# A change to a kernel

A Trainium2 kernel in raw Bass. Each change is traced through the code before it is run; then its result is given, and at the end why.

## The inputs

From the reference program:

~~~python
kernel_name = 'mk_xattn_ffn_d1_seqx_r4_72a2ea'
~~~

The reference program's inputs, by name, type and shape:

~~~text
x: float32 [32, 128, 256]
ctx_1024: float32 [32, 128, 256]
L0_xattn_igate_kernel: float32 [768, 4]
L0_xattn_igate_bias: float32 [4]
L0_xattn_fgate_kernel: float32 [768, 4]
L0_xattn_fgate_bias: float32 [4]
L0_xattn_outnorm_scale: float32 [256]
L0_ffn_router_w: float32 [8, 256]
L0_ffn_w1: float32 [8, 256, 1024]
L0_ffn_w2: float32 [8, 1024, 256]
~~~

## The kernel

This version passes the check below. Parts that the changes do not touch are left out, as marked.

~~~python
from contextlib import ExitStack
import numpy as np
import concourse.bass as bass
from concourse import mybir
ALU = mybir.AluOpType
ACT = mybir.ActivationFunctionType
AX = mybir.AxisListType
F32, F16, BF16, I32 = mybir.dt.float32, mybir.dt.float16, mybir.dt.bfloat16, mybir.dt.int32
P = 128
NB, S, D = 32, 128, 256
NH, DH = 4, 64
NE, HID = 8, 1024
G = 4
NG = NB // G
NT = NB * S
CK = D // P
MK = HID // P
R = G * NH
GC = 2 * NH
ROW = D + 4
REGION = NT + P
RING = 3
VW = DH + 2
WIDE = 128
TILES = 2 * NT // P + NE - 1
OUT = 2 * RING
SPARE = NE * REGION
PIECES = 2
WSCALE = 16.0
W1, W2 = CK * HID, MK * D
EPS = 1e-5
NEG = -1e30
# ... lines 33 to 39 stand in the diff
C_CEN = C_TRI + P
C_W8 = C_CEN + P
C_EBASE = C_W8 + NE
C_THR = C_EBASE + NE
C_TILE = C_THR + NB + 1
C_TOK = C_TILE + TILES
C_LA = C_TOK + NB
C_LB = C_LA + 1
C_MM = C_LB + 1
C_RA = C_MM + 1
C_RB = C_RA + 1
C_F32 = C_RB + NH
B_IDENT = 0
B_MASK = B_IDENT + P
B_TRI = B_MASK + NH * P
B_ONES = B_TRI + P
B_BASE = B_ONES + P
C_BF = B_BASE + NE
def after(eng, sem, value):
    if isinstance(value, int) and value <= 0:
        return
    eng.wait_ge(sem, value)
def apart(eng, sem):
    eng.sem_inc(sem, 1)
def build(nc, x, ctx_t, gate_w_in, gate_b_in, gamma, rw_t, w1, w2, cf, cb, pad_rows, out):
    with ExitStack() as stack:
        def sb(name, shape, dt=F32):
            return stack.enter_context(nc.sbuf_tensor(name, shape, dt))
        def ps(name, shape, dt=F32):
            return stack.enter_context(nc.psum_tensor(name, shape, dt))
        def sem(name):
            return stack.enter_context(nc.semaphore(name))
        rows = nc.dram_tensor("rows", (SPARE + P, ROW), F32, kind="Internal").ap()
        wsplit = nc.dram_tensor("wsplit", (NE, P, 2 * (W1 + W2)), F16, kind="Internal").ap()
        cst = sb("cst", [P, C_F32])
        cbf = sb("cbf", [P, C_BF], BF16)
        ident = cst[:, C_IDENT:C_IDENT + P]
        tri = cst[:, C_TRI:C_TRI + P]
        tri_h = cbf[:, B_TRI:B_TRI + P].bitcast(F16)
        ones_h = cbf[:, B_ONES:B_ONES + P].bitcast(F16)
        base_h = cbf[:, B_BASE:B_BASE + NE].bitcast(F16)
        pad = sb("pad", [P, ROW])
        gate_all = sb("gate_all", [P, 2 * CK * GC + WIDE])
        gate_w = gate_all[:, 0:3 * CK * GC].rearrange("p (j n) -> p j n", j=3 * CK)
        gate_b = sb("gate_b", [P, G, GC])
        gam = sb("gam", [P, D])
        rw_all = sb("rw_all", [P, CK * NE + WIDE])
        rwT = rw_all[:, 0:CK * NE].rearrange("p (j n) -> p j n", j=CK)
        mhalf = sb("mhalf", [P, R])
        xa = sb("xa", [P, NB, D])
        kT = [sb(f"kT{p}", [P, G, CK, P]) for p in range(3)]
        vt_all = [sb(f"vt{p}", [P, R * VW + WIDE - VW]) for p in range(2)]
        vt = [v[:, 0:R * VW].rearrange("p (b h d) -> p b h d", b=G, h=NH) for v in vt_all]
        st1 = sb("st1", [P, G, 6])
        mv1 = sb("mv1", [P, G, 2])
        ve1 = sb("ve1", [P, G])
        rs1 = sb("rs1", [P, G])
        nm1 = sb("nm1", [P, G])
        xn = sb("xn", [P, G, D])
        qT = [sb(f"qT{p}", [P, G, CK, P]) for p in range(2)]
        gsb = sb("gsb", [P, G, GC])
        ga = sb("ga", [P, G, NH])
        ge = sb("ge", [P, G, NH])
        gl_ = sb("gl_", [P, G, NH])
        lf = sb("lf", [P, G, NH])
        csb = sb("csb", [P, G, NH])
        at = sb("at", [P, G, 32])
        ms = sb("ms", [P, P])
        lA = sb("lA", [P, P])
        rM = sb("rM", [P, NH, P])
        mm_ = sb("mm", [P, G, NH])
        en = [sb(f"en{p}", [P, R]) for p in range(2)]
        dt_ = [sb(f"dt{i}", [P, 2, 512]) for i in range(2)]
        ct = [sb(f"ct{i}", [P, 2, 512]) for i in range(2)]
        u = sb("u", [P, R, VW])
        sq = sb("sq", [P, R, DH])
        ss = sb("ss", [P, R])
        n0 = sb("n0", [P, R])
        n1 = sb("n1", [P, R])
        n2 = sb("n2", [P, R])
# ... lines 120 to 161 left out
        LEN = max(j1 - j0 for j0, j1 in STAGES.values())
        le, lw = (sb(f"tile_order{i}", [P, LEN, NE]) for i in range(2))
        idr = sb("idr", [P, TILES])
        etab = sb("etab", [P, TILES])
        ekey = sb("ekey", [P, TILES])
        adr = sb("adr", [P, TILES])
        ad2 = sb("ad2", [P, TILES])
        tab = sb("tab", [P, 3, TILES], I32)
# ... lines 170 to 235 left out
        s_kq = sem("kq_ready")
        s_ct = sem("scores_ready")
        s_pv = sem("pv_ready")
# ... lines 239 to 241 left out
        s_n = sem("normaliser_steps")
# ... lines 243 to 247 left out
        s_tg = sem("head_gamma")
# ... lines 249 to 302 left out
        NN = 4
# ... lines 304 to 310 left out
        def quarters(T, part, lo, hi):
            n = 4 * BEATS.get(T, 0)
            q0 = 4 * first_beat(T)
            for q in range(q0 + n * lo // 32, q0 + n * hi // 32):
                i = q // 4
                part(q % 4, i, i % RING, i % OUT, i // RING)
        def rest(eng, part):
# ... lines 318 to 320 left out
            n = (TILES - 1 - U) // OUT
# ... lines 322 to 324 left out
            for i in range(U + OUT * n, TILES):
# ... lines 326 to 328 left out
        def _(sp):
            def load_x(g):
                sp.dma_start(xa[:, G * g:G * (g + 1), :], x[:, G * g:G * (g + 1), :]).then_inc(s_x[g], 16)
            def load_k(g):
                after(sp, s_kq, 2 * (g - 2))
# ... lines 334 to 379 left out
            def load_tiles(T):
                j0, j1 = STAGES[T]
                listed = T - 1
                sp.wait_ge(s_tab, 1 + sorted(STAGES).index(T))
                for p in range(2):
                    sp.wait_ge(s_sc[p], 16 * (2 * G * ((listed + 1 - p) // 2) + 1))
                if j1 == TILES:
# ... lines 387 to 400 left out
            def step(T, k, n, t, m, l):
                if k is not None and k > 1:
                    if T < min(STAGES):
                        load_k(k)
                    if k + 1 < NG and T < min(STAGES) - 1:
                        load_x(k + 1)
                    if T == min(STAGES) - 1:
# ... lines 408 to 413 left out
                if l is not None and T <= min(STAGES):
                    store_x1(l)
                if T - 1 in STAGES:
                    load_tiles(T - 1)
            groups(step)
            load_tiles(max(STAGES))
            sp.wait_ge(s_oa, 16 * TILES)
        @block.tensor
        def _(pe):
# ... lines 423 to 487 left out
            def scores(g, h):
# ... lines 489 to 501 left out
                mm.then_inc(s_kq, 1)
            def values(g, b):
# ... lines 504 to 523 left out
                mm.then_inc(s_pv, 1)
# ... lines 525 to 532 left out
            def logits(g):
# ... lines 534 to 540 left out
                after(pe, s_nc, sum(T < g + 2 for T in STAGES))
# ... lines 542 to 615 left out
            def part(s, i, k, o, it):
                prev = (i - 1, (k - 1) % RING, (o - 1) % OUT, it - (k == 0))
                if s == 0:
                    hidden(i, k, it, 0)
                    if not (isinstance(i, int) and i == TILES - 1):
# ... lines 621 to 627 left out
            def step(T, k, n, t, m, l):
# ... lines 629 to 672 left out
                if T in STAGES:
# ... lines 674 to 686 left out
            last = (TILES - 1, (TILES - 1) % RING, (TILES - 1) % OUT, (TILES - 1) // RING)
# ... lines 688 to 690 left out
        def _(act):
# ... lines 692 to 707 left out
            def turned(g, h):
                act.wait_ge(s_tq, 2 * g + h + 1)
                if h == 0:
                    after(act, s_kq, 2 * (g - 1))
# ... lines 712 to 728 left out
            def floor(g):
                act.wait_ge(s_mm, g + 1)
                after(act, s_n, NN * (g - 1))
# ... lines 732 to 738 left out
            def values(g, b):
                act.wait_ge(s_pv, 4 * g + b + 1)
# ... lines 741 to 748 left out
            def head_root(g):
                act.wait_ge(s_n, NN * (g + 1))
# ... lines 751 to 754 left out
            def centred(g, h):
                act.wait_ge(s_cen, 2 * g + h + 1)
                after(act, s_pv, 4 * (g - 1))
# ... lines 758 to 778 left out
            def load_kc(g):
                act.wait_ge(s_kq, 2 * (g - 2))
# ... lines 781 to 810 left out
            def step(T, k, n, t, m, l):
                if T in BEATS and first_beat(T) > 0 and (t is not None or l is not None):
                    act.preload_act_table_set("natural_log_exp_and_others")
                if k is not None and T >= min(STAGES):
                    load_kc(k)
                if l is not None and T > min(STAGES):
# ... lines 817 to 872 left out
                if T == max(STAGES):
# ... lines 874 to 889 left out
            cross(TILES - 1, (TILES - 1) % OUT)
        @block.vector
        def _(dve):
# ... lines 893 to 929 left out
            def head_norm(g):
# ... lines 931 to 933 left out
            def head_gamma(g):
# ... lines 935 to 937 left out
            def residual(g):
# ... lines 939 to 941 left out
            def scores(g, h, par):
                dve.wait_ge(s_kq, 2 * g + h + 1)
                dve.wait_ge(s_dt, 4 * g + 2 * h + 2)
                after(dve, s_pv, 4 * (g - 1) + 2 * h + 2)
# ... lines 946 to 998 left out
            def router(g, j):
# ... lines 1000 to 1075 left out
            def head_var(g, j):
                if j == 0:
                    dve.wait_ge(s_u, G * (g + 1))
                    dve.wait_ge(s_en, g + 1)
                    dve.scalar_tensor_tensor(n0[:, :], u[:, :, DH], -1.0, en[g % 2][:, :], ALU.mult, ALU.max
                                             ).then_inc(s_n, 1)
# ... lines 1082 to 1084 left out
                elif j == 2:
                    dve.wait_ge(s_n, NN * g + 1)
                    dve.tensor_tensor(n1[:, :], n0[:, :], u[:, :, DH], ALU.max).then_inc(s_n, 1)
                elif j == 3:
                    dve.wait_ge(s_n, NN * g + 2)
                    dve.scalar_tensor_tensor(n2[:, :], n1[:, :], 2e-6, n1[:, :], ALU.add, ALU.mult).then_inc(s_n, 1)
                elif j == 4:
                    dve.wait_ge(s_ss, g + 1)
                    dve.wait_ge(s_n, NN * g + 3)
                    after(dve, s_hrs, g)
                    dve.scalar_tensor_tensor(hv[:, :], ss[:, :], 1e-12, n2[:, :], ALU.add, ALU.add).then_inc(s_n, 1)
# ... lines 1096 to 1100 left out
            def listed(T):
                j0, j1 = STAGES[T]
                return j0, j1, j1 - j0, j1 == TILES, cst[:, C_TILE + j0:C_TILE + j1]
            def list_counts(T):
                j0, j1, n, last, q_b = listed(T)
                dve.wait_ge(s_cnt, 1 + sorted(STAGES).index(T))
# ... lines 1107 to 1109 left out
                dve.wait_ge(s_nc, 1 + sorted(STAGES).index(T))
# ... lines 1111 to 1135 left out
                link(dve.tensor_tensor(idr[:, f:j1], etab[:, f:j1], etab[:, f - RING:j1 - RING], ALU.not_equal))
                link(dve.tensor_copy(tab[:, 0, j0:j1], etab[:, j0:j1]))
                link(dve.tensor_copy(tab[:, 1, j0:j1], adr[:, j0:j1]))
                dve.tensor_copy(tab[:, 2, j0:j1], idr[:, j0:j1]).then_inc(s_tab, 1)
                if not last:
                    link(dve.tensor_scalar(mc[:, 1:NE + 1], ctl[:, :], float(n), None, ALU.min))
                    link(dve.tensor_tensor(taken[:, :], mc[:, 1:NE + 1], mc[:, 0:NE], ALU.subtract))
                    link(dve.tensor_tensor(done[:, 0:NE], done[:, 0:NE], taken[:, :], ALU.add))
                    link(dve.scalar_tensor_tensor(dd33[:, :], done[:, 1:NE + 1], float(REGION // P), done[:, 0:NE],
                                                  ALU.add, ALU.subtract))
            def copies(i, k, o):
                xp = TB[:, 0:CK * P].rearrange("p (j n) -> p j n", j=CK)
                dve.wait_ge(s_xtp, i + 1)
                after(dve, s_h, 2 * (i - RING + 1))
                dve.tensor_copy(xT[k][:, 0:CK, :], xp).then_inc(s_xth, 1)
                dve.wait_ge(s_xth, i + 1)
                dve.tensor_tensor(xT[k][:, CK:2 * CK, :], xp, xT[k][:, 0:CK, :], ALU.subtract).then_inc(s_xtc, 1)
                after(dve, s_yo, i - OUT + 1)
                after(dve, s_yc, i - OUT + 1)
                after(dve, s_cw, i)
                key_i = ekey[:, i:i + 1] if isinstance(i, int) else ekey[:, bass.ds(i, 1)]
                dve.tensor_scalar(cw0[:, :], xrow[k][:, D + 3:D + 4], key_i,
                                  xrow[k][:, D + 1:D + 2], ALU.is_equal, ALU.mult).then_inc(s_cw0, 1)
                dve.wait_ge(s_cw0, i + 1)
                after(dve, s_oa, 16 * (i - OUT + 1))
                dve.tensor_copy(dst[o][:, :], xrow[k][:, D:D + 1].bitcast(I32))
                dve.tensor_tensor(cw[o][:, :], cw0[:, :], xrow[k][:, D + 2:D + 3], ALU.add).then_inc(s_cw, 1)
            def low(i, o, a):
                dve.wait_ge(s_gf, 2 * i + a + 1)
                dve.wait_ge(s_gh, 2 * i + a + 1)
                after(dve, s_m2, 2 * i + a - 3)
                dve.tensor_tensor(gl[o % 2][a][:, :, :], gf[a].rearrange("p (m n) -> p m n", m=4),
                                  gh[o % 2][a][:, :, :], ALU.subtract).then_inc(s_glo, 1)
            def sum_up(i, o):
                dve.wait_ge(s_yc, i + 1)
                after(dve, s_oa, 16 * (i - OUT + 1))
                dve.scalar_tensor_tensor(yo[o], YB[o % 2][:, 0:D], cw[o][:, 0:1], yc, ALU.mult, ALU.add
                                         ).then_inc(s_yo, 1)
            def part(s, i, k, o, it):
                if s == 0:
                    low(i, o, 0)
                elif s == 1 and not (isinstance(i, int) and i == TILES - 1):
                    copies(i + 1, (k + 1) % RING, (o + 1) % OUT)
                elif s == 2:
                    low(i, o, 1)
                elif s == 3 and not (isinstance(i, int) and i == 0):
                    sum_up(i - 1, (o - 1) % OUT)
            x_stats(0)
            dve.memset(gate_all[:, 3 * CK * GC:], 0.0)
            dve.memset(rw_all[:, CK * NE:], 0.0)
            dve.memset(at[:, :, :], 0.0)
            dve.memset(done[:, :], 0.0)
            dve.memset(mc[:, :], 0.0)
            dve.memset(dd33[:, :], float(REGION // P))
            dve.wait_ge(s_gw, 16)
            dve.tensor_tensor(gate_w[:, CK:2 * CK, :], gate_w[:, CK:2 * CK, :], gate_w[:, 2 * CK:3 * CK, :], ALU.add
                              ).then_inc(s_gws, 1)
            x_moments(0)
            x_shift(0)
            x_stats(1)
            dve.wait_ge(s_cst, 16)
            dve.wait_ge(s_sml, N_SML)
            dve.wait_ge(s_cbf, 16)
            dve.tensor_copy(msk[0][:, 0, :], base_h).then_inc(s_gws, 1)
            dve.tensor_scalar(gam[:, :], gam[:, :], EPS ** -0.5, None, ALU.mult).then_inc(s_gws, 1)
            dve.wait_ge(s_gws, 3)
            def step(T, k, n, t, m, l):
                def if_k(f, *a):
                    if k is not None and k > 0:
                        f(k, *a)
                def if_n(f, *a):
                    if n is not None:
                        f(n, *a)
                def if_t(f, *a):
                    if t is not None:
                        f(t, *a)
                def if_m(f, *a):
                    if m is not None:
                        f(m, *a)
                def if_l(f, *a):
# ... lines 1216 to 1231 stand in the diff
                    if_m(x1_stats, 0)
                    if_l(router, 6)
                    if_m(x1_stats, 1)
                    if_l(router, 7)
                    if_m(x1_stats, 2)
                    if_l(router, 8)
                    if_m(x1_stats, 3)
                    if_l(router, 9)
                    if_m(x1_moments, 0)
                    if_n(gates_biased)
                    if_l(router, 10)
                    if_m(x1_moments, 1)
                    if_m(x1_moments, 2)
                    if_l(router, 11)
                    if_m(x1_moments, 3)
                    if_l(router, 12)
                    if_t(scores, 1, 0)
                    if_l(router, 13)
                    if_t(scores, 1, 1)
                    quarters(T, part, 0, 2)
                else:
                    for j in range(14):
                        if_l(router, j)
                    quarters(T, part, 0, 2)
                    if_m(head_norm)
                    quarters(T, part, 2, 3)
                    if_m(head_gamma)
                    quarters(T, part, 3, 4)
                    if_m(residual)
                    for b in range(G):
                        if_m(x1_stats, b)
                    for b in range(G):
                        if_m(x1_moments, b)
                    quarters(T, part, 4, 5)
                if_n(log_forget)
                if T <= min(BEATS):
                    quarters(T, part, 2, 5)
                if_n(decay_in)
                if_n(cumsum_copy)
                low_now = SPLIT.get(T, ())[:1] if T not in LATE else ()
                for e in low_now:
                    weights_low(e, 0)
                if_l(meta, 0)
                if_k(x_moments)
                quarters(T, part, 5, 7)
                if_m(x1_shift)
                quarters(T, part, 7, 8)
                if_n(cummax)
                quarters(T, part, 8, 9)
                if_l(slots)
                if_l(meta, 2)
                quarters(T, part, 9, 11)
                if_l(meta, 1)
                if_n(rows_right)
                if_l(meta, 3)
                if_k(x_shift)
                if_l(meta, 4)
                quarters(T, part, 11, 13)
                if_n(max_token)
                quarters(T, part, 13, 14)
                if T in STAGES:
                    list_counts(T)
                quarters(T, part, 14, 16)
                if T in STAGES:
                    list_experts(T)
                quarters(T, part, 16, 18)
                for e in low_now:
                    weights_low(e, 1)
                if_t(head_var, 0)
                if_t(head_var, 2)
                if_t(head_var, 3)
                if_t(head_var, 1)
                if T in STAGES:
                    list_rows(T)
                quarters(T, part, 18, 20)
                if_t(head_var, 4)
                if T + 3 < NG:
                    x_stats(T + 3)
                if t is not None and T not in BEATS:
                    head_newton(t)
                quarters(T, part, 20, 32)
                for e in SPLIT.get(T, ())[len(low_now):]:
                    weights_low(e, 0)
                    weights_low(e, 1)
            groups(step)
            rest(dve, part)
            sum_up(TILES - 1, (TILES - 1) % OUT)
        @block.gpsimd
        def _(pool):
            for p in range(2):
                pool.memset(vt[p][:, :, :, DH:VW], 1.0).then_inc(s_prepg, 1)
                pool.memset(vt_all[p][:, R * VW:], 0.0).then_inc(s_prepg, 1)
            pool.memset(mhalf[:, :], -0.5).then_inc(s_prepg, 2)
            pool.wait_ge(s_prepg, 6)
            def x_rstd(g):
                pool.wait_ge(s_mv1, G * (g + 1))
                pool.tensor_scalar(ve1[:, :], mv1[:, :, 1], EPS, None, ALU.add).then_inc(s_ve1, 1)
                pool.wait_ge(s_ve1, g + 1)
                after(pool, s_xn, g)
                after(pool, s_nm1, g)
                pool.tensor_tensor(rs1[:, :], ve1[:, :], mhalf[:, 0:G], ALU.pow).then_inc(s_rs1, 1)
            def x1_rstd(g):
                pool.wait_ge(s_mv2, G * (g + 1))
                pool.tensor_scalar(ve2[:, :], mv2[:, :, 1], EPS, None, ALU.add).then_inc(s_ve2, 1)
                pool.wait_ge(s_ve2, g + 1)
                after(pool, s_xn2, 2 * g)
                pool.tensor_tensor(rs2[:, :], ve2[:, :], mhalf[:, 0:G], ALU.pow).then_inc(s_rs2, 1)
            def head_rstd(g):
                pool.wait_ge(s_n, NN * (g + 1))
                after(pool, s_hn, g)
                pool.tensor_tensor(hrs[:, :], hv[:, :], mhalf[:, :], ALU.pow).then_inc(s_hrs, 1)
            def scatter(g, b):
                if b == 0:
                    pool.wait_ge(s_xn2, 2 * (g + 1))
                    pool.wait_ge(s_meta, g + 1)
                    pool.wait_ge(s_slot, g + 1)
                for k in range(2):
                    pool.indirect_dma_start(
                        out=rows[:, :], out_offset=bass.IndirectOffsetOnAxis(ap=slot[g % 2][:, k, b:b + 1], axis=0),
                        in_=rowb[g % 2][:, b, :], in_offset=None).then_inc(s_sc[g % 2], 16)
            x_rstd(0)
            def pad_spare():
                pool.wait_ge(s_prep, 16)
                pool.dma_start(rows[SPARE:SPARE + P, :], pad[:, :]).then_inc(s_sc[0], 16)
                pool.dma_start(out[NT:NT + P, :], pad[:, 0:D]).then_inc(s_sc[1], 16)
            stored = [0]
            def add(i, o):
                if isinstance(i, int):
                    for T, (j0, j1) in STAGES.items():
                        if j0 <= i:
                            while stored[0] <= T - 2:
                                pool.wait_ge(s_x1o[stored[0]], 16)
                                stored[0] += 1
                    if i == 0:
                        pool.wait_ge(s_sc[1], 16)
                pool.wait_ge(s_yo, i + 1)
                pool.wait_ge(s_cw, i + 1)
                if not (isinstance(i, int) and i == 0):
                    pool.wait_ge(s_oa, 16 * i)
                    apart(pool, s_apart["pool"])
                pool.indirect_dma_start(
                    out=out[:, :], out_offset=bass.IndirectOffsetOnAxis(ap=dst[o][:, 0:1], axis=0),
                    in_=yo[o], in_offset=None, compute_op=ALU.add).then_inc(s_oa, 16)
            def part(s, i, k, o, it):
# ... lines 1376 to 1381 stand in the diff
                if m is not None and T > min(BEATS):
                    x1_rstd(m)
                if k is not None and k > 0:
                    x_rstd(k)
# ... lines 1386 to 1404 stand in the diff
            while stored[0] < NG:
                pool.wait_ge(s_x1o[stored[0]], 16)
                stored[0] += 1
            rest(pool, part)
            add(TILES - 1, (TILES - 1) % OUT)
            pool.wait_ge(s_oa, 16 * TILES)
def constants():
    part = np.arange(P)
    cf = np.zeros((P, C_F32), np.float32)
    cf[:, C_IDENT:C_IDENT + P] = np.eye(P)
    cf[:, C_TRI:C_TRI + P] = part[:, None] <= part[None]
    cf[:, C_CEN:C_CEN + P] = np.eye(P) - (part[:, None] // DH == part[None] // DH) / DH
    cf[:, C_W8:C_W8 + NE] = NE - np.arange(NE)
    cf[:, C_EBASE:C_EBASE + NE] = REGION * np.arange(NE)
    cf[:, C_THR:C_THR + NB + 1] = P * np.arange(NB + 1)
    for odd, (j0, j1) in enumerate(sorted(STAGES.values())):
        start = 0
        for p in range(RING):
            lane = [i for i in range(j0, j1) if i % RING == p]
            order = np.arange(start, start + len(lane))
            cf[:, [C_TILE + i for i in lane]] = order[::-1] if odd % 2 else order
            start += len(lane)
    cf[:, C_TOK:C_TOK + NB] = P * np.arange(NB)[None] + part[:, None]
    row = part % 32
    cf[:, C_LA] = row < NH
    cf[:, C_LB] = (row >= NH) & (row < 2 * NH)
    cf[:, C_MM] = (row >= NH) & (row < 2 * NH)
    cf[:, C_RA] = row < NH
    for h in range(NH):
        col = C_RB + 2 * (h % 2) + h // 2
        cf[row == h, col] = 1.0
        cf[row == NH + h, col] = -1.0
    cb = np.zeros((P, C_BF), np.float32)
    cb[:, B_IDENT:B_IDENT + P] = np.eye(P)
    cb[:, B_MASK:B_MASK + NH * P] = np.tile(np.where(part[None] < part[:, None], NEG, 0.0), (1, NH))
    cb = (cb.view(np.uint32) >> 16).astype(np.uint16)
    halves = np.zeros((P, 2 * P + NE), np.float16)
    halves[:, 0:P] = part[:, None] < part[None]
    halves[:, P:2 * P] = 1.0
    halves[:, 2 * P:] = REGION // P * np.arange(NE)
    cb[:, B_TRI:] = halves.view(np.uint16)
    pad = np.zeros((P, ROW), np.float32)
    pad[:, D] = (NT + part).astype(np.int32).view(np.float32)
    return cf, cb, pad
def laid_out(inputs):
    a = {n: np.asarray(v, np.float32) for n, v in inputs.items()}
    x, ctx = a["x"], a["ctx_1024"]
    gates = np.concatenate([a["L0_xattn_igate_kernel"], a["L0_xattn_fgate_kernel"]], 1)
    gw = np.zeros((3 * CK, P, GC), np.float32)
    gw[:, :, 0:2 * NH] = gates.reshape(3 * CK, P, 2 * NH)
    gb = np.zeros((P, G, GC), np.float32)
    gb[:, :, 0:NH] = a["L0_xattn_igate_bias"]
    gb[:, :, NH:2 * NH] = a["L0_xattn_fgate_bias"]
    cf, cb, pad = constants()
    return {
        "x": x.transpose(1, 0, 2),
        "ctx_t": ctx.reshape(NB, S, CK, P).transpose(3, 0, 2, 1),
        "gate_w": gw.transpose(1, 0, 2),
        "gate_b": gb,
        "gamma": a["L0_xattn_outnorm_scale"],
        "router_t": a["L0_ffn_router_w"].reshape(NE, CK, P).transpose(2, 1, 0),
        "w1": a["L0_ffn_w1"],
        "w2": a["L0_ffn_w2"],
        "const_f32": cf, "const_half": cb, "const_pad": pad,
    }
def kernel(**inputs):
    import concourse.bacc as bacc
    from concourse.bass_utils import run_bass_kernel_spmd
    nc = bacc.Bacc("TRN2", target_bir_lowering=False, num_devices=1)
    arrays, args = {}, []
    for name, a in laid_out(inputs).items():
        a = np.ascontiguousarray(a)
        arrays[f"in_{name}"] = a
        args.append(nc.dram_tensor(f"in_{name}", a.shape, mybir.dt.from_np(a.dtype), kind="ExternalInput").ap())
    out = nc.dram_tensor("out", (NT + P, D), F32, kind="ExternalOutput").ap()
    build(nc, *args, out)
    r = run_bass_kernel_spmd(nc, [arrays], core_ids=[0])
    return r.results[0]["out"][:NT].reshape(NB, S, D)
~~~

## The check

Each version is built for the chip and then run in the instruction-level simulator with its race detector on. The run must end, and the outputs must be finite and agree with the reference within bounds. A version can fail by a data race, a semaphore race, a deadlock, NaN or inf, wrong values, a read of memory that it has not written, or a refusal by the build. The simulator fills memory that was never written with NaN and refuses most reads of bytes that still belong to an earlier tile. The race detector takes semaphore waits and drains, with what follows from them, as order. Queue order serves between TensorE's matmuls and transposes, except in the row-tile case below; on another engine it does not order a compute instruction's write after an earlier compute instruction's read, whatever the distance. It also counts as data races, when nothing orders them, two engines on one PSUM bank and 32-partition quadrant, reads included; two matmuls from different row tiles of one tiling mode into one bank and quadrant; and two Pool instructions in which different Q7 cores both read or both write the same 16 partitions, the cores being counted from each operand's start partition. A wait on an engine's compute instruction covers its earlier compute instructions. Most reads of SBUF or PSUM bytes last written under another tensor's name are refused, padding included.

## Change 1, to the kernel above

~~~diff
--- before.py
+++ after.py
@@ -33,7 +33,7 @@
 SPLIT = {-1: (0,), 0: (1, 2), 1: (3,), 2: (4,), 3: (5,), 4: (6,), 5: (7,)}
 LATE = (-2, -1, 1)
 BEATS = {7: 8, 8: 8, 9: 8}
-STAGES = {5: (0, 25), 9: (25, TILES)}
+STAGES = {6: (0, 33), 9: (33, TILES)}
 U = sum(BEATS.values())
 C_IDENT = 0
 C_TRI = C_IDENT + P
@@ -1216,16 +1216,16 @@
                     if l is not None:
                         f(l, *a)
                 if T <= min(BEATS):
+                    if_m(head_norm)
                     if_l(router, 0)
+                    if_m(head_gamma)
                     if_l(router, 1)
                     if_t(scores, 0, 0)
                     if_l(router, 2)
+                    if_m(residual)
+                    if_l(router, 3)
+                    if_l(router, 4)
                     if_t(scores, 0, 1)
-                    if_l(router, 3)
-                    if_m(head_norm)
-                    if_l(router, 4)
-                    if_m(head_gamma)
-                    if_m(residual)
                     if T == min(BEATS):
                         copies(0, 0, 0)
                     if_l(router, 5)
@@ -1376,6 +1376,9 @@
                 if s == 3 and not (isinstance(i, int) and i == 0):
                     add(i - 1, (o - 1) % OUT)
             def step(T, k, n, t, m, l):
+                if l is not None and 0 < l and T not in BEATS:
+                    pool.wait_ge(s_kq, 2 * t + 1)
+                    scatter(l - 1, 3)
                 if m is not None and T <= min(BEATS):
                     x1_rstd(m)
                 quarters(T, part, 0, 5)
@@ -1386,19 +1389,26 @@
                 quarters(T, part, 5, 9)
                 if l is not None:
                     scatter(l, 0)
-                    if T in BEATS:
-                        scatter(l, 1)
-                quarters(T, part, 9, 13)
+                if l is not None and T not in BEATS:
+                    pool.wait_ge(s_pv, 4 * t + 3)
+                    scatter(l, 1)
+                    pool.wait_ge(s_pv, 4 * t + 4)
+                    pool.wait_ge(s_n, NN * (t + 1))
+                    scatter(l, 2)
+                    if T + 1 in BEATS:
+                        scatter(l, 3)
+                quarters(T, part, 9, 12)
+                if l is not None and T in BEATS:
+                    scatter(l, 1)
+                quarters(T, part, 12, 15)
                 if l is not None and T in BEATS:
                     scatter(l, 2)
-                    scatter(l, 3)
-                quarters(T, part, 13, 19)
+                quarters(T, part, 15, 18)
                 if t is not None and T in BEATS:
                     head_rstd(t)
-                if l is not None and T not in BEATS:
-                    for b in range(1, G):
-                        scatter(l, b)
-                quarters(T, part, 19, 32)
+                if l is not None and T in BEATS:
+                    scatter(l, 3)
+                quarters(T, part, 18, 32)
                 if T == 0:
                     pad_spare()
             groups(step)
~~~

### Trace

**1. Hunks in order.**
- `STAGES` goes from `{5: (0, 25), 9: (25, TILES)}` to `{6: (0, 33), 9: (33, TILES)}`. This touches `LEN`, `C_TILE` columns, `etab`/`idr`/`tab` ranges, `s_tab`, `s_cnt`, `s_nc`, the `s_sc` thresholds in `load_tiles`, the SP/ACT split of K loads and x1 stores, and `stored` in `add`.
- DVE `step`, `T <= min(BEATS)`: `head_norm`, `head_gamma` and `residual` move earlier; `router` 3 and 4 move before `scores, 0, 1`.
- Pool `step` start: for `l > 0` outside BEATS, a wait on `s_kq` and `scatter(l - 1, 3)`.
- Pool middle: outside BEATS, scatters 1 and 2 follow waits on `s_pv` and `s_n`; `scatter(l, 3)` only if `T + 1 in BEATS`. In BEATS, scatters 1, 2, 3 come after quarters 12, 15, 18, and `head_rstd` after 18 instead of 19.

**2. Step indices.** `logits(g)` waits for `sum(T < g + 2 for T in STAGES)`, which fits l = T-2. `load_tiles` uses `listed = T - 1` groups, so groups 0..T-2, which agrees. The last T is 9 with l = 7. `head_rstd(t)` in BEATS fits t = T (only t = 7), and m = T-1, k = T+2.

**3. Are 33 full tiles certain after five groups?** `TILES` = 64+7 = 71. Five groups hold 5·4·128·2 = 5120 routed rows. Eight experts can leave at most 8·127 = 1016 rows in partial tiles, so 4104 rows are in full tiles: over 32, so at least 33. The old pair gives 4096-1016 = 3080, over 24, so 25. The constant fits. The second stage has 38 tiles; `LEN` falls from 46 to 38, so `le` and `lw` shrink and space cannot be the trouble.

**4. Do the tables join at 33?** `constants()` derives lanes from `STAGES` by `i % RING` and covers all 71 columns. `idr` compares `etab[:, f - RING:j1 - RING]`; for f = 33 it reads etab 30 on, of which 30 to 32 were written by stage 6. `done` is advanced with `float(n)` for n = 33. The boundary need not be a multiple of RING (25 was not). Closed.

**5. Is each scatter issued exactly once?**
- T=2, l=0: no deferred one; b = 0, 1, 2.
- T=3, l=1: `scatter(0, 3)`, then group 1 b = 0, 1, 2.
- T=4, 5: groups 1 and 2 b=3, then groups 2 and 3 b = 0..2.
- T=6, l=4: `scatter(3, 3)`, then group 4 b = 0, 1, 2, and 3, since 7 is in BEATS.
- T=7: no deferred call; group 5 b = 0 after quarter 9, 1 after 12, 2 after 15, 3 after 18. T=8 and T=9 are alike.

Each group gets four calls of two DMAs. The `b == 0` waits come first in program order each time and cover the later b.

**6. Thresholds of `load_tiles(6)`.** SP runs it in step 7. p=0: 16·(8·3+1) = 400, groups 0, 2, 4 and the pad. p=1: 16·(8·2+1) = 272, groups 1, 3 and the pad. All are issued by the end of Pool step 6. Had `scatter(4, 3)` been deferred, Pool step 7 would not issue it and SP would wait for ever; `if T + 1 in BEATS` closes that.

Could group 5's increments stand in for group 3's at 272? Group 5 uses `rowb[1]`, the buffer of group 3, and its refill must follow group 3's full count. That wait is among the left-out lines and is unchanged; the count it needs still names whole groups.

**7. Do the new Pool waits form a cycle?** At T=4 (t=4, l=2), Pool first waits for `s_kq` 9, which PE raises in scores(4,0). DVE reaches `scores, 0, 0` before `x1_shift(3)`, behind which ACT's `x1_norm(3, 0)` writes `rowb[1]` and needs `scatter(1, 3)`. PE scores need q, K and score buffers, not that row buffer. Then come `x1_rstd(3)` and `x_rstd(6)`, both ahead of the long waits, so DVE `x1_shift` and `x_shift` can proceed.

`scatter(2, 0)` needs `s_meta` and `s_slot` 3, from DVE `meta` in this step; `meta` needs group 0's scatters, the last issued in step 3.

Next, `s_pv` 19 and 20 and `s_n` 20. The increments of `s_n` per group are j = 0, 2, 3, 4, so four, equal to `NN`. They come from `head_var(4, ·)` in the same DVE step. Before j=4, DVE waits for `s_u`, `s_en`, `s_ss`, and `s_hrs` 4, the previous group's; outside BEATS that comes from `head_newton` on DVE. None needs group 2 scatters 1..3. At T=6 (t=6) the values are 27, 28 and 28, and `list_rows(6)` depends on counts, not on scatters. No cycle in printed lines.

**8. Are the new waits unambiguous?** The printed `s_kq` and `s_pv` increments are PE's and those of `s_n` are DVE's, each in one queue and attached to the producing instruction. t is an integer wherever l is outside BEATS (T = 2..6). These waits add only delay.

**9. BEATS interleave.** `part` on Pool acts only at s = 3: quarters 3, 7, 11, 15, 19, ... Moving `head_rstd` from 19 to 18 skips quarter 18, s = 2, where Pool does nothing. It waits for `s_n` 32, after DVE quarters 18 and 19. At T=7, DVE `sum_up(3)` waits `s_oa` at 16·(3-5), below zero, so no wait; `copies(5)` waits at 16·0, likewise none. Pool standing before add(3) does not stop DVE. Closed.

**10. SP blocked in `load_tiles(6)`.** BEATS process tiles 0..23; tiles 24..32 are consumed in `rest`. With three buffers SP may now stand in this call until after the groups. Does anyone need SP in steps 8 and 9? k is None, `store_x1` on SP stops at T = 6, and ACT stores for `T > min(STAGES)`. So only `load_tiles(9)` follows, for tiles from 33. Pool's wait for all `s_x1o` before `rest` depends on ACT stores of 5, 6, 7. No cycle.

**11. Output order.** `add(0)` now waits for `stored[0] <= 4`, groups 0..4; SP stores group 4 at T=6 before `load_tiles(6)`. Tiles 0..32 hold tokens of these groups only. Accumulates remain chained by `s_oa`, which matters as the Trainium skill's DMA page says an accumulate beside another write of the same bytes loses data. Closed.

**12. SP/ACT load split.** `load_k(7)` moves to SP at T=5, waiting for `s_kq` 10: scores 0..4 done, and `kT[1]` was last read by group 4. `load_kc` is not called any more. x(7) is now loaded at T=4 by `load_x(k + 1)` with k=6. The block at `T == min(STAGES) - 1` now runs with k=7 instead of 6; its lines are left out. A fault there cannot be shown.

**13. DVE moves.** `head_norm(m)` at T ≤ 7 uses `hrs` from `head_newton` of the previous DVE step (T-1 ≤ 6 is outside BEATS). It needs no score of group t, so placing it before `scores, 0, 0` does not invert a dependency. The relative order norm, gamma, residual, then `x1_stats` holds. The router sequence stays 0..4 in order. Adjacent gamma and router ops use separate groups; the skill's warning on same-engine read-after-write asks for a wait, and the bodies' waits are left out but travel with them.

**14. Counter release at T=6.** logits(4) waits for 0 in `s_nc`, then stage 6 counts; logits(5) waits for 1. The stage-9 count follows logits(7), which waits for 1. `s_tab` targets are 1 and 2 by sorted index. Consistent.

**15. Weighing.** No fault is shown. The riskiest new access is the deferred `scatter(l - 1, 3)` against the stage-one gather, closed by the `T + 1 in BEATS` branch and the 400/272 thresholds. The remaining risk is the unseen SP block with k = 7. The version is expected to pass.

Verdict before the run: it passes the check (chance of passing: 77 in 100).

### Result

The version passed the check.

## Why change 1 passed

A near version deadlocked:

~~~text
DeadlockException: Deadlock detected!
simulate(): machine quiescent with 5 timeline(s) still parked — deadlock:
  Core 0: PL waits for PE, PE waits for SP, SP waits for PL.
  The program has branches, so an instruction said to be still to come may never run.
  Core 0: PL is stuck at I-13661 (RegisterMove, just before kernel.py:1349): kq_ready (Sem148) is 14 and must be >= 15. PE I-6847 (Matmult, kernel.py:500) would add 1, but comes 11 instructions after I-6835, where PE is stuck; 1 more instruction would add to it.
[cut]
~~~

From that version to this one:

~~~diff
--- before.py
+++ after.py
@@ -1377,7 +1377,6 @@
                     add(i - 1, (o - 1) % OUT)
             def step(T, k, n, t, m, l):
-                if l is not None and 0 < l and T <= min(BEATS):
-                    if t is not None:
-                        pool.wait_ge(s_kq, 2 * t + 1)
+                if l is not None and 0 < l and T not in BEATS:
+                    pool.wait_ge(s_kq, 2 * t + 1)
                     scatter(l - 1, 3)
                 if m is not None and T <= min(BEATS):
@@ -1397,4 +1396,6 @@
                     pool.wait_ge(s_n, NN * (t + 1))
                     scatter(l, 2)
+                    if T + 1 in BEATS:
+                        scatter(l, 3)
                 quarters(T, part, 9, 12)
                 if l is not None and T in BEATS:
~~~

The riskiest place is the last scatter of group 4. In step 7 SP runs `load_tiles(6)`: `listed` is 5, so it waits for `s_sc[0]` at 16·(8·3+1) = 400, which includes both DMAs of `scatter(4, 3)`. Here `if T + 1 in BEATS: scatter(l, 3)` issues them in Pool step 6, after waits that step 6 work on PE and DVE meets. Step 7 has no deferred call, because its guard reads `T not in BEATS`.

The near version's guard was `T <= min(BEATS)`, so at T=7 Pool first waited for `s_kq` ≥ 2·7+1 = 15 and only then issued `scatter(4, 3)`. The message has that number: `kq_ready` is 14 and must be 15, and PE is stuck 11 instructions before the matmul that would add 1. SP waits for Pool, likely with `s_sc[0]` at 368 of 400. PE waits for SP, likely for tile data of the first list; PE's wait is not printed.

The deciding rule comes from the code and the message: a scatter counted by a stage's gather must not stand behind PE work that needs that gather.

The trace in hindsight. The forecast was right. Step 6 decided it: it derives 400 and 272 and says that with `scatter(4, 3)` deferred SP would wait for ever. The near run confirms that deferring `scatter(4, 3)` hangs; the cycle through PE and `s_kq` at 15 is one that the trace did not draw. Step 5's call list and step 7's values recount correctly. Step 6 rested on a left-out wait for the refill of `rowb[1]`; step 7 on unseen bodies of PE scores, `list_rows` and `head_newton`; step 12 left the SP block with k = 7 open; step 13 relied on unseen waits inside the moved bodies. The pass settles these doubts for the checker; a chip run was not run.

To carry over. When deferring a scatter into a later step behind a wait on another engine, compute the gather's semaphore threshold at the stage boundary. Check that each counted DMA is issued before any wait on work that itself needs the gathered data or that comes after such work on its engine.
